# A change to a kernel

A Trainium2 kernel in raw Bass. Each change is traced through the code before it is run; then its result is given, and at the end why.

## The inputs

From the reference program:

~~~python
kernel_name = 'mk_prb_d1_jaxref_r8_80b134'
~~~

The reference program's inputs, by name, type and shape:

~~~text
L0_attn_x: float32 [4, 1024, 128]
L0_attn_wq: float32 [128, 128]
L0_attn_bq: float32 [128]
L0_attn_wk: float32 [128, 128]
L0_attn_bk: float32 [128]
L0_attn_wv: float32 [128, 128]
L0_attn_bv: float32 [128]
L0_attn_wo: float32 [128, 128]
L0_attn_bo: float32 [128]
L0_ffn_norm_scale: float32 [128]
L0_ffn_gate_w: float32 [32, 128]
L0_ffn_gate_b: float32 [32]
L0_ffn_w1: float32 [32, 256, 128]
L0_ffn_b1: float32 [32, 256]
L0_ffn_w2: float32 [32, 128, 128]
L0_ffn_b2: float32 [32, 128]
~~~

## The kernel

This version passes the check below. Parts that the changes do not touch are left out, as marked.

~~~python
from contextlib import ExitStack
import concourse.bass as bass
from concourse import mybir
F32 = mybir.dt.float32
BF16 = mybir.dt.bfloat16
I32 = mybir.dt.int32
U32 = mybir.dt.uint32
ALU = mybir.AluOpType
ACT = mybir.ActivationFunctionType
AX = mybir.AxisListType
P = 128
D = 128
BATCHES = 4
SEQ = 1024
TOKENS = BATCHES * SEQ
TILES = TOKENS // P
BT = SEQ // P
E = 32
K = 4
CAP = TOKENS + P
SLOT_TILES = 160
ROW = D + 2
DEST, WEIGHT = D, D + 1
# ... lines 24 to 29 stand in the diff
UNSEEN = -1.0e30
LIMIT, ALPHA = 7.0, 1.702
EPS = 1e-5
# ... lines 33 to 40 stand in the diff
PT_AT = [0, 2, 4, 6, 8, 9, 10, 11, 12]
def layer(nc, x, wqkv, bq, bk, bv, wo, bo, norm_scale, gate_wT, gate_b, experts, b2, out):
    slots = nc.dram_tensor("slots", [DUMMY + P, ROW], F32).ap()
    parts = nc.dram_tensor("parts", [TOKENS * K, D], F32).ap()
    plan_dram = nc.dram_tensor("plan", [2 * P, 2], I32).ap()
    ctx = ExitStack()
    with ctx:
        def sb(name, shape, dt=F32):
            return ctx.enter_context(nc.sbuf_tensor(name, shape, dt))
        def sem(name):
            return ctx.enter_context(nc.semaphore(name))
        xs = sb("xs", [P, TILES, D])
        wqkv_s = sb("wqkv_s", [P, 3, D])
        wo_s = sb("wo_s", [P, D])
        wvo_s = sb("wvo_s", [P, D])
        bias_s = sb("bias_s", [P, 4])
# ... lines 57 to 59 left out
        gate_raw = sb("gate_raw", [P, E])
        gate_s = sb("gate_s", [P, E])
        b2_s = sb("b2_s", [E + 1, D])
        ident = sb("ident", [P, P])
        earlier = sb("earlier", [P, P], BF16)
        ones_bf = sb("ones_bf", [P, P], BF16)
        ones2 = sb("ones2", [P, 2])
        iota_e = sb("iota_e", [P, E])
        iota_i = sb("iota_i", [P, E], I32)
        ident_bf = sb("ident_bf", [P, P], BF16)
        unseen = sb("unseen", [P, 2 * P], BF16)
        cap_mask = sb("cap_mask", [P, P])
        extra = sb("extra", [P, 1])
        id_i = sb("id_i", [P, SPREAD], I32)
        ids = sb("ids", [P, SPREAD])
        tile_no_i = sb("tile_no_i", [P, 2], I32)
        tile_no = sb("tile_no", [P, 2])
        pad_rows = sb("pad_rows", [P, ROW])
        bnst = sb("bnst", [P, BT, 6])
# ... lines 79 to 87 stand in the diff
        rs_b = sb("rs_b", [P, BT])
        xnT = sb("xnT", [P, SEQ])
        qT = sb("qT", [P, SEQ])
        kT = sb("kT", [P, SEQ])
        v = sb("v", [P, BT, D])
        lg = sb("lg", [P, BT, E])
        mx = sb("mx", [P, BT, 8])
        mi = sb("mi", [P, BT, 8], U32)
        dlt = sb("dlt", [P, BT, K])
        ex = sb("ex", [P, BT, K])
        esum = sb("esum", [P, BT])
        erec = sb("erec", [P, BT])
        wk = sb("wk", [P, BT, K])
        idxf = sb("idxf", [P, BT, K])
        elg = sb("elg", [P, BT, E])
# ... lines 103 to 120 left out
        nt_i = sb("nt_i", [P, E], I32)
        nt_s = sb("nt_s", [P, E], I32)
# ... lines 123 to 131 left out
        plan = sb("plan_s", [P, 2, 2], I32)
        plan_row = sb("plan_row", [1, 4 * P], I32)
        pad_at = sb("pad_at", [P, E], I32)
        wx = sb("wx", [P, U, WCOLS])
        xg = sb("xg", [P, U, ROW])
# ... lines 137 to 148 left out
        big = ctx.enter_context(nc.psum_tensor("big", [P, 2, 1024], F32))
        mid = ctx.enter_context(nc.psum_tensor("mid", [P, 2, 512], F32))
        o_ps_t = ctx.enter_context(nc.psum_tensor("o_ps_t", [P, 512], F32))
# ... lines 152 to 154 left out
        x_loaded = [sem(f"x_loaded{b}") for b in range(BATCHES)]
        const_loaded = sem("const_loaded")
        pool_const = sem("pool_const")
# ... lines 158 to 174 left out
        tile_in = [sem(f"tile_in{u}") for u in range(U)]
        xg_ps, xg_done, h_ps, g_done = sem("xg_ps"), sem("xg_done"), sem("h_ps"), sem("g_done")
        b1p_done, l_done, sl_done, hw_done = sem("b1p_done"), sem("l_done"), sem("sl_done"), sem("hw_done")
        y_ps, y_done = sem("y_ps"), sem("y_done")
# ... lines 179 to 186 left out
        def upto(eng, s, n):
            if not isinstance(n, int) or n > 0:
                eng.wait_ge(s, n + 1)
        def bcast(ap, shape):
            return ap.broadcast_to(shape)
        @block.sync
        def _(sp):
            x_v = x.rearrange("(i p) d -> p i d", p=P)
            sp.dma_start(xs[:, 0:BT, :], x_v[:, 0:BT, :]).then_inc(x_loaded[0], 16)
            sp.dma_start(wqkv_s[:], wqkv).then_inc(const_loaded, 16)
            sp.dma_start(bias_s[:, 0:1], bq).then_inc(const_loaded, 16)
            sp.dma_start(bias_s[:, 1:2], bk).then_inc(const_loaded, 16)
            sp.dma_start(bias_s[:, 2:3], norm_scale).then_inc(const_loaded, 16)
            sp.dma_start(gate_raw[:], gate_wT).then_inc(const_loaded, 16)
            sp.dma_start(gate_b_b[:], gate_b.partition_broadcast(P)).then_inc(const_loaded, 16)
            sp.dma_start(bias_s[:, 3:4], bv).then_inc(const_loaded, 16)
# ... lines 203 to 208 stand in the diff
                for g in range(2):
                    sp.wait_ge(scattered[g], 16 * HALF * (c + 1))
                    sp.sem_inc(pay_free, 1)
            sp.wait_ge(planned, PLAN)
            sp.dma_start(plan_dram.rearrange("(q p) c -> p q c", p=P), plan[:]).then_inc(plan_out, 16)
            sp.wait_ge(pool_const, PAD_READY)
            sp.dma_start(slots[DUMMY:DUMMY + P, :], pad_rows[:]).then_inc(padded, 16)
            sp.wait_ge(plan_out, 16)
            sp.dma_start(plan_row[:], plan_dram.rearrange("(a n) c -> a (n c)", a=1)).then_inc(plan_back, 16)
            pad_reg = [sp.alloc_register(f"pad_reg{n}") for n in range(PADS)]
            with sp.Fori(0, E // PADS) as t:
                sp.reg_load(pad_reg, pad_at[0:1, bass.ds(t * PADS, PADS)])
                for r in pad_reg:
                    sp.dma_start(slots[bass.ds(sp.snap(r, min_val=0, max_val=DUMMY - P), P), :], pad_rows[:])\
# ... lines 223 to 244 stand in the diff
            out_v = out.rearrange("(i p) d -> p i d", p=P)
            n_chunks = TILES // CH
            for q in range(n_chunks + LB - 1):
                if q < n_chunks:
                    if q >= LB:
                        sp.wait_ge(summed, 3 * (q - LB) + 1)
                    sp.dma_start(yl[:, q % LB].rearrange("p i k d -> p i (k d)"),
                                 parts_v[:, q * CH:(q + 1) * CH, :]).then_inc(sum_in[q % LB], 16)
                k = q - LB + 1
                if k >= 0:
                    sp.wait_ge(summed, 3 * k + 3)
                    sp.dma_start(out_v[:, k * CH:(k + 1) * CH, :], xs[:, k * CH:(k + 1) * CH, :]).then_inc(stored, 16)
            sp.wait_ge(stored, 16 * n_chunks)
        @block.gpsimd
        def _(pool):
            made = [0]
            def const(ins, then=True):
                made[0] += 1
                ins.then_inc(pool_const, 1)
                if then:
                    pool.wait_ge(pool_const, made[0])
            const(pool.memset(ident[:], 0.0))
            const(pool.affine_select(out=ident[:], in_=ident[:], compare_op=ALU.not_equal, fill=1.0, base=0,
                                     pattern=[[-1, P]], channel_multiplier=1), False)
            const(pool.memset(ident_bf[:], 0.0))
            const(pool.affine_select(out=ident_bf[:], in_=ident_bf[:], compare_op=ALU.not_equal, fill=1.0, base=0,
                                     pattern=[[-1, P]], channel_multiplier=1), False)
            const(pool.memset(ones_bf[:], 1.0))
            const(pool.affine_select(out=earlier[:], in_=ones_bf[:], compare_op=ALU.is_gt, fill=0.0, base=0,
                                     pattern=[[1, P]], channel_multiplier=-1), False)
            const(pool.iota(iota_i[:], [[1, E]], base=0, channel_multiplier=0), False)
            const(pool.iota(id_i[:], [[K * P, BT], [1, K]], base=0, channel_multiplier=K), False)
            const(pool.iota(tile_no_i[:], [[P, 2]], base=0, channel_multiplier=1), False)
            const(pool.memset(cap_mask[:], 3.0e38))
            const(pool.affine_select(out=cap_mask[:], in_=cap_mask[:], compare_op=ALU.is_ge, fill=MASKED, base=-2,
                                     pattern=[[1, P]], channel_multiplier=-1), False)
            const(pool.memset(unseen[:], 0.0))
            const(pool.affine_select(out=unseen[:], in_=unseen[:], compare_op=ALU.is_ge, fill=UNSEEN, base=-2,
                                     pattern=[[1, 2 * P]], channel_multiplier=-1), False)
            const(pool.memset(vs_pad[:], 0.0), False)
            const(pool.memset(bv_last[:], 0.0), False)
            const(pool.memset(extra[:], float(SEQ - P)))
            const(pool.affine_select(out=extra[:], in_=extra[:], compare_op=ALU.is_ge, fill=0.0, base=-(P - 2),
                                     pattern=[[0, 1]], channel_multiplier=1), False)
            const(pool.memset(pad_rows[:], 0.0), False)
            const(pool.memset(one_row[:], 1.0))
            const(pool.iota(pad_rows[:, DEST:DEST + 1].bitcast(I32), [[0, 1]], base=NOWHERE, channel_multiplier=0))
            assert made[0] == PAD_READY
            slot_limit = pool.to_reg(DUMMY - 1)
            part_limit = pool.to_reg(TOKENS * K - 1)
            with pool.Fori(0, BATCHES) as c:
                for g in range(2):
                    upto(pool, pay_done, BT * c + 4 * g + 4)
                    pool.sem_inc(pool_go, 1)
                    upto(pool, route, ROUTE * c + POS_AT[g])
                    pool.sem_inc(pool_go, 1)
                    for n in range(HALF * g, HALF * g + HALF):
                        pool.indirect_dma_start(slots, bass.IndirectOffsetOnAxis(pos[:, n:n + 1], 0),
                                                pay[:, n, :], None, bounds_check=slot_limit, oob_is_err=False)\
                            .then_inc(scattered[g], 16)
            with pool.Fori(0, SLOT_TILES // U) as it:
                for u in range(U):
                    upto(pool, y_done, it * U + u + 1)
                    pool.sem_inc(pool_go, 1)
                    pool.indirect_dma_start(parts, bass.IndirectOffsetOnAxis(xg[:, u, DEST:DEST + 1].bitcast(U32), 0),
# ... lines 310 to 312 left out
        def _(pe):
            pe.wait_ge(const_loaded, 16 * NCONST)
            pe.wait_ge(pool_const, PAD_READY)
            pe.wait_ge(dve_const, DVE_CONST)
            head_start(pe, xnT_ps, lg_ps, qk_ps, v_ps, rank_ps, s_ps, pt_ps, o_ps, vs_ps, ct_ps, b2_ps, xg_ps, h_ps, y_ps)
            def rows_T(r):
                upto(pe, pt_done, 12 * r - 10)
                for g in range(2):
                    upto(pe, xn_done, BT * r + 4 * (g + 1))
                    for j in range(4):
                        last = pe.transpose(mid[:, g, P * j:P * j + P], xn[:, 4 * g + j, :], ident[:])
                    last.then_inc(xnT_ps, 1)
            def logits(r):
                upto(pe, xnT_done, 2 * r + 2)
                upto(pe, route, ROUTE * r - ROUTE + RANKS_READ)
                for j in range(BT):
                    last = pe.matmul(lg_ps_v[:, j, :], xnT[:, P * j:P * j + P], gate_s[:], start=True, stop=True)
                last.then_inc(lg_ps, 1)
            def ranks(r):
                upto(pe, route, ROUTE * r + MEMBER)
                pe.matmul(rank_ps_v, ones_bf[:], bcast(seen[:].unsqueeze(1), [P, BT, E]), start=True, stop=False)
                for j in range(BT - 1):
                    pe.matmul(rank_ps_v[:, j + 1:BT, :], ones_bf[:],
                              bcast(member[:, j, :].unsqueeze(1), [P, BT - 1 - j, E]), start=False, stop=False)
                pe.matmul(rank_ps_v, earlier[:], member[:], start=False, stop=True).then_inc(rank_ps, 1)
            def comb_T(c):
                upto(pe, route, ROUTE * c + COMB)
                for g in range(2):
                    upto(pe, p_done, BT * c + 3 + g)
                    for j in range(4):
                        last = pe.transpose(big[:, g, 512 + P * j:512 + P * j + P], comb[:, 4 * g + j, :], ident[:])
                    last.then_inc(ct_ps, 1)
            def expert_bias(c):
                for g in range(2):
                    upto(pe, ct_done, 2 * c + g + 1)
                    for j in range(4):
                        last = pe.matmul(big[:, g, 512 + P * j:512 + P * j + P],
                                         combT[:, P * (4 * g + j):P * (4 * g + j + 1)], b2_s[:], start=True, stop=True)
                    last.then_inc(b2_ps, 1)
            def project_qk(r, g):
                for w in range(2):
                    if g == 0:
                        upto(pe, b2_added, 2 * r - 1 + w)
                    else:
                        upto(pe, qk_done, 4 * r + 1 + w)
                    pe.matmul(big[:, w, 512:1024], wqkv_s[:, w, :], xnT[:, 512 * g:512 * g + 512],
                              start=True, stop=True).then_inc(qk_ps, 1)
            def project_v(r):
                for g in range(2):
                    upto(pe, pt_done, 12 * r - 12 + (PT_AT[4], 12)[g])
                    for j in range(4):
                        last = pe.matmul(mid[:, 1 - g, P * j:P * j + P],
                                         xnT[:, P * (4 * g + j):P * (4 * g + j + 1)], wvo_s[:],
                                         start=True, stop=True)
                    last.then_inc(v_ps, 1)
            def scores(c, i):
# ... lines 369 to 374 left out
                for a in range(0, w, 512):
                    n = min(512, w - a)
                    last = pe.matmul(big[:, i % 2, a:a + n], qT[:, P * i:P * i + P],
                                     kT[:, P * i + a:P * i + a + n], start=True, stop=(a > 0 or i == BT - 1))
                if i < BT - 1:
                    last = pe.matmul(big[:, i % 2, 0:2 * P], ident_bf[:], unseen[:], start=False, stop=True)
                last.then_inc(s_ps, 1)
            def transpose_probs(c, i, r):
# ... lines 383 to 387 left out
                if i == 1 and r is not None:
                    upto(pe, xnT_done, 2 * r + 2)
                nb = BT - i
                for m in range((nb + 3) // 4):
                    for j in range(4 * m, min(nb, 4 * m + 4)):
                        last = pe.transpose(mid[:, m, P * (j % 4):P * (j % 4) + P],
                                            prob[:, i % 2, P * j:P * j + P], ident[:])
                    last.then_inc(pt_ps, 1)
            def sum_values(c):
                upto(pe, acc_done, BT * c)
                for j in range(BT - 1):
                    last = pe.matmul(o_ps_t[:, 0:2], v[:, j, :], ones2[:], start=(j == 0), stop=(j == BT - 2))
                last.then_inc(vs_ps, 1)
            def values(c, i):
# ... lines 402 to 407 left out
                for j in range(nb):
                    last = pe.matmul(o_ps_t[:, 0:D], probT[:, i % 2, P * j:P * j + P], v[:, i + j, :],
                                     start=(j == 0), stop=(j == nb - 1 and i < BT - 1))
                if i == BT - 1:
                    last = pe.matmul(o_ps_t[:, 0:D], vs_pad[:], ident[:], start=False, stop=True)
                last.then_inc(o_ps, 1)
            def attend(c, r):
                for i in range(BT):
                    transpose_probs(c, i, r)
                    if i == 0 and r is None:
                        upto(pe, route, ROUTE * BATCHES)
# ... lines 419 to 427 left out
                    if r is not None:
                        if i == 0:
                            rows_T(r)
                        if i == 1:
                            logits(r)
                        if i == RANK_STEP:
                            ranks(r)
                        if i in (6, 7):
                            project_qk(r, i - 6)
                    if i >= 1:
                        values(c, i - 1)
                values(c, BT - 1)
                if r is not None:
                    project_v(r)
                    scores(r, 0)
                    scores(r, 1)
            pe.matmul(o_ps_t[:, 0:D], wqkv_s[:, 2, :], wo_s[:], start=True, stop=True)
# ... lines 445 to 455 stand in the diff
                attend(c, c + 1)
            attend(BATCHES - 1, None)
# ... lines 458 to 495 stand in the diff
            act.wait_ge(dve_const, DVE_CONST)
            head_start(act, v_done, vs_done, xnT_done, rs_done, tt_done, qk_done, ex_done, pay_done, p_done, pt_done, ct_done, xg_done, sl_done, y_done)
            def rows_T(r):
                for g in range(2):
                    upto(act, xnT_ps, 2 * r + g + 1)
                    act.copy(xnT[:, 512 * g:512 * g + 512], mid[:, g, :]).then_inc(xnT_done, 1)
            def row_scales(r):
                act.copy(rs_b[:], stat[:, 2, bass.ds(r * BT, BT)]).then_inc(rs_done, 1)
            def rms_rows(r):
                upto(act, rs_done, r + 1)
                upto(act, pay_done, BT * r)
                for j in range(BT):
                    act.activation(tt[:, j, :], xn[:, j, :], ACT.Copy, scale=rs_b[:, j:j + 1]).then_inc(tt_done, 1)
            def payload(r, g, free):
                if free is not None:
# ... lines 511 to 515 left out
            def top_exp(r):
                upto(act, route, ROUTE * r + DLT)
# ... lines 518 to 524 left out
            def qk(c, g, w):
                upto(act, qk_ps, 4 * c + 2 * g + w + 1)
                act.activation((qT, kT)[w][:, 512 * g:512 * g + 512], big[:, w, 512:1024], ACT.Identity,
                               bias=(bq_scaled[:, 0:1], bias_s[:, 1:2])[w], scale=(SCALE, 1.0)[w]).then_inc(qk_done, 1)
# ... lines 529 to 549 left out
            def attend(c, r):
                for i in range(BT):
                    if i + 1 < BT:
                        exps(c, i + 1)
                    if i == 3 and r is not None:
# ... lines 555 to 560 left out
                    if r is not None:
# ... lines 562 to 571 left out
                if r is not None:
                    v_in(r)
                    exps(r, 0)
                    payload(r, 1, 2 * c + 2)
            rows_T(0)
            row_scales(0)
            rms_rows(0)
            for g in range(2):
                for w in range(2):
                    qk(0, g, w)
            v_in(0)
            top_exp(0)
            payload(0, 0, None)
            payload(0, 1, None)
            exps(0, 0)
            with act.Fori(0, BATCHES - 1) as c:
                attend(c, c + 1)
            attend(BATCHES - 1, None)
# ... lines 590 to 632 stand in the diff
            dve.wait_ge(dve_const, n_const[0])
            const(dve.memset(comb[:, :, E:E + 1], 1.0))
            n_stat = [0]
            def stat_step(ins, wait=True):
                n_stat[0] += 1
# ... lines 638 to 653 stand in the diff
                    for j in range(BT):
                        stat_step(dve.bn_stats(bnst[:, j, :], xs[:, b * BT + j, :]), j == BT - 1)
                    for j in range(BT):
# ... lines 657 to 671 stand in the diff
                upto(dve, route, ROUTE * r + k)
            def normalise(r):
                dve.tensor_copy(st_b[:], stat[:, :, bass.ds(r * BT, BT)]).then_inc(st_done, 1)
                upto(dve, st_done, r + 1)
                upto(dve, tt_done, BT * r)
                for j in range(BT):
                    dve.tensor_scalar(xn[:, j, :], xs[:, bass.ds(r * BT + j, 1), :].rearrange("p a d -> p (a d)"),
                                      st_b[:, 0, j:j + 1], st_b[:, 1, j:j + 1], ALU.subtract, ALU.mult)\
                       .then_inc(xn_done, 1)
            def start_output(r):
                upto(dve, xn_done, BT * r + BT)
                rows = xs[:, bass.ds(r * BT, BT), :]
                dve.tensor_tensor(rows, rows, xn[:], ALU.add).then_inc(base_done, 1)
            def gate(r):
                upto(dve, lg_ps, r + 1)
                dve.tensor_tensor(lg[:], lg_ps_v, bcast(st_b[:, 2, :].unsqueeze(2), [P, BT, E]), ALU.mult)\
                   .then_inc(lg_done, 1)
                upto(dve, lg_done, 2 * r + 1)
                dve.tensor_tensor(lg[:], lg[:], bcast(gate_b_b[:].unsqueeze(1), [P, BT, E]), ALU.add)\
                   .then_inc(lg_done, 1)
            def top(r):
# ... lines 693 to 696 left out
            def top_index(r):
# ... lines 698 to 707 left out
            def one_hot(r):
                own(r, 3)
                dve.tensor_tensor(onehot[:], bcast(iota_e[:].unsqueeze(1), [P, SPREAD, E]),
                                  bcast(idxf[:].rearrange("p j k -> p (j k)").unsqueeze(2), [P, SPREAD, E]),
                                  ALU.is_equal).then_inc(route, 1)
            def members(r):
                own(r, 4)
                hot = onehot[:].rearrange("p (j k) e -> p j k e", k=K)
                dve.tensor_tensor(pairs[:], hot[:, :, 0:2, :], hot[:, :, 2:4, :], ALU.add).then_inc(route, 1)
                own(r, 5)
                dve.tensor_tensor(member[:], pairs[:, :, 0, :], pairs[:, :, 1, :], ALU.add).then_inc(route, 1)
            def members_sum(r):
                own(r, 6)
                dve.tensor_reduce(seen_add[:], member[:].rearrange("p j e -> p e j"), AX.X, ALU.add)\
                   .then_inc(route, 1)
            def slot_ranks(r):
                own(r, 7)
                upto(dve, rank_ps, r + 1)
                dve.tensor_tensor(cw[:].rearrange("p (j k) e -> p j k e", k=K),
                                  onehot[:].rearrange("p (j k) e -> p j k e", k=K),
                                  bcast(rank_ps_v.unsqueeze(2), [P, BT, K, E]), ALU.mult).then_inc(route, 1)
                dve.tensor_tensor(seen[:], seen[:], seen_add[:], ALU.add).then_inc(route, 1)
                own(r, 8)
                dve.tensor_reduce(rank[:], cw[:], AX.X, ALU.add).then_inc(route, 1)
            def weights(r):
                upto(dve, ex_done, 2 * r + 2)
                dve.tensor_reduce(esum[:], ex[:], AX.X, ALU.add).then_inc(route, 1)
                own(r, 11)
                dve.reciprocal(erec[:], esum[:]).then_inc(route, 1)
                own(r, 12)
                dve.tensor_tensor(wk[:], ex[:], bcast(erec[:].unsqueeze(2), [P, BT, K]), ALU.mult)\
                   .then_inc(route, 1)
# ... lines 740 to 749 stand in the diff
                                  wk[:].rearrange("p j k -> p (j k)")[:, n].unsqueeze(2), 1.0 / ALPHA, None, ALU.mult)\
# ... lines 751 to 757 stand in the diff
            def add_bias(c, g):
                upto(dve, b2_ps, 2 * c + g + 1)
                if g == 0:
                    upto(dve, acc_done, BT * c + 4)
                rows = xs[:, bass.ds(c * BT + 4 * g, 4), :]
                dve.tensor_tensor(rows, rows, big[:, g, 512:1024].rearrange("p (j d) -> p j d", d=D), ALU.add)\
                   .then_inc(b2_added, 1)
            def row_max(c, i):
                w = SEQ - P * i
                upto(dve, s_ps, BT * c + i + 1)
                if i == BT - 1:
                    dve.tensor_tensor(big[:, i % 2, 0:P], big[:, i % 2, 0:P], cap_mask[:], ALU.min)\
                       .then_inc(masked, 1)
                    upto(dve, masked, c + 1)
                dve.tensor_reduce(neg_m[:, i:i + 1], big[:, i % 2, 0:w], AX.X, ALU.max, negate=True).then_inc(smax, 1)
            def add_attention(c, k):
                if k == 0:
                    upto(dve, base_done, c + 1)
                if k >= 4:
                    upto(dve, b2_added, 2 * c + 2)
                upto(dve, o_ps, BT * c + k + 1)
                if k == BT - 1:
                    dve.tensor_tensor(rsum[:, k:k + 1], rsum[:, k:k + 1], extra[:], ALU.add).then_inc(den_done, 1)
                    upto(dve, den_done, (BT + 1) * c + BT)
                dve.reciprocal(rden[:, k:k + 1], rsum[:, k:k + 1]).then_inc(den_done, 1)
                upto(dve, den_done, (BT + 1) * c + k + (2 if k == BT - 1 else 1))
                row = xs[:, bass.ds(c * BT + k, 1), :].rearrange("p a d -> p (a d)")
                dve.scalar_tensor_tensor(row, o_ps_t[:, 0:D], rden[:, k:k + 1], row, ALU.mult, ALU.add)\
                   .then_inc(acc_done, 1)
# ... lines 787 to 793 stand in the diff
                    if i == 0:
                        for step in between.get(i, []):
                            step(r)
                    if i + 2 < BT:
                        row_max(c, i + 2)
                    if i > 0:
                        for step in between.get(i, []):
                            step(r)
                    if i == 5:
                        add_bias(c, 0)
                        add_bias(c, 1)
                    if i >= 1:
                        add_attention(c, i - 1)
                    if i == 7 and r is not None:
                        address(r, 0, 2 * c + 1)
                add_attention(c, BT - 1)
                if r is not None:
# ... lines 811 to 816 stand in the diff
                ins.then_inc(planned, 1)
                dve.wait_ge(planned, n_plan[0])
            def make_plan():
                dve.wait_ge(cnt_ps, 1)
                plan_step(dve.tensor_copy(cnt[:], rt_ps_t[:, 0:E]))
                plan_step(dve.tensor_scalar(nt_i[:], cnt[:], float(P - 1), None, ALU.add))
                plan_step(dve.tensor_scalar(nt_s[:], nt_i[:], 7, None, ALU.logical_shift_right))
                plan_step(dve.tensor_copy(nt[:], nt_s[:]))
                plan_step(dve.tensor_tensor_scan(ct[:], one_row[:], nt[:], 0.0, ALU.mult, ALU.add))
                plan_step(dve.tensor_tensor(ge[:], bcast(ct[:].unsqueeze(1), [P, 2, E]),
                                            bcast(tile_no[:].unsqueeze(2), [P, 2, E]), ALU.is_le))
                plan_step(dve.tensor_reduce(eidx[:], ge[:], AX.X, ALU.add))
                plan_step(dve.tensor_tensor(gt[:], ge[:], bcast(nt[:].unsqueeze(1), [P, 2, E]), ALU.mult))
                plan_step(dve.tensor_reduce(excl[:], gt[:], AX.X, ALU.add))
                plan_step(dve.tensor_tensor(loc[:], tile_no[:], excl[:], ALU.subtract))
                plan_step(dve.tensor_scalar(row_f[:], eidx[:], float(CAP), None, ALU.mult))
                plan_step(dve.scalar_tensor_tensor(loc[:], loc[:], float(P), row_f[:], ALU.mult, ALU.add))
                plan_step(dve.tensor_scalar(plan[:, :, 0], eidx[:], float(E - 1), None, ALU.min))
                plan_step(dve.tensor_scalar(plan[:, :, 1], loc[:], float(DUMMY), None, ALU.min))
# ... lines 836 to 861 stand in the diff
            attend(BATCHES - 1, None)
            def tile_HW(it, u):
# ... lines 864 to 870 stand in the diff
                n = it * U + u
# ... lines 872 to 894 stand in the diff
                dve.tensor_tensor(ya[:, q % 2], y[:, :, 0:2, :], y[:, :, 2:4, :], ALU.add).then_inc(summed, 1)
                dve.wait_ge(summed, 3 * q + 1)
                dve.tensor_tensor(yb[:, q % 2], ya[:, q % 2, :, 0, :], ya[:, q % 2, :, 1, :], ALU.add).then_inc(summed, 1)
                dve.wait_ge(summed, 3 * q + 2)
                rows = xs[:, q * CH:(q + 1) * CH, :]
                dve.tensor_tensor(rows, rows, yb[:, q % 2], ALU.add).then_inc(summed, 1)
                dve.wait_ge(summed, 3 * q + 3)
PAD_READY = 20
DVE_CONST = 10
def kernel(**inputs):
    import numpy as np
    import concourse.bacc as bacc
    from concourse.bass_utils import run_bass_kernel_spmd
    a = {n.replace("L0_attn_", "").replace("L0_ffn_", "f_"): np.asarray(v) for n, v in inputs.items()}
    w1 = a["f_w1"].reshape(E, D, 2, D)
    b1 = a["f_b1"].reshape(E, D, 2)
    experts = np.concatenate([w1[:, :, 0].transpose(0, 2, 1), w1[:, :, 1].transpose(0, 2, 1),
                              a["f_w2"].transpose(0, 2, 1), b1], axis=2)
    arrays = {
# ... lines 914 to 917 left out
        "gate_wT": a["f_gate_w"].T, "gate_b": a["f_gate_b"], "experts": experts, "b2": a["f_b2"],
# ... lines 919 to 925 left out
    return r.results[0]["out"].reshape(BATCHES, SEQ, D)
~~~

## The check

Each version is built for the chip and then run in the instruction-level simulator with its race detector on. The run must end, and the outputs must be finite and agree with the reference within bounds. A version can fail by a data race, a semaphore race, a deadlock, NaN or inf, wrong values, a read of memory that it has not written, or a refusal by the build. The simulator fills memory that was never written with NaN and refuses most reads of bytes that still belong to an earlier tile.

## Change 1, to the kernel above

~~~diff
--- before.py
+++ after.py
@@ -24,6 +24,7 @@
 NOWHERE = 1 << 20
 DUMMY = E * CAP
 WCOLS = 3 * D + 2
+AHEAD = 7
 U = 16
 SCALE = float(D) ** -0.5
 MASKED = -1.0e9
@@ -33,8 +34,8 @@
 SPREAD = K * BT
 HALF = SPREAD // 2
 ROUTE = 23
-DLT, MEMBER, RANKS_READ, COMB = 2, 6, 8, 15
-POS_AT = [19, 23]
+DLT, MEMBER, RANKS_READ, COMB = 2, 6, 8, 23
+POS_AT = [17, 21]
 RANK_STEP = 5
 PADS = 8
 PLAN = 15
@@ -79,9 +80,9 @@
         mv = sb("mv", [P, TILES, 2])
         stat = sb("stat", [P, 3, TILES])
         nv = sb("nv", [P, 2, TILES])
-        nh = sb("nh", [P, TILES])
-        nu = sb("nu", [P, TILES])
-        nbits = sb("nbits", [P, TILES], I32)
+        nh = sb("nh", [P, 2, TILES])
+        nu = sb("nu", [P, 2, TILES])
+        nbits = sb("nbits", [P, 2, TILES], I32)
         st_b = sb("st_b", [P, 3, BT])
         xn = sb("xn", [P, BT, D])
         tt = sb("tt", [P, BT, D])
@@ -203,6 +204,7 @@
             sp.dma_start(wo_s[:], wo).then_inc(const_loaded, 16)
             sp.dma_start(b2_s[0:E, :], b2).then_inc(const_loaded, 16)
             sp.dma_start(b2_s[E:E + 1, :], bo).then_inc(const_loaded, 16)
+            sp.wait_ge(x_loaded[0], 16)
             for b in range(1, BATCHES):
                 sp.dma_start(xs[:, b * BT:(b + 1) * BT, :], x_v[:, b * BT:(b + 1) * BT, :]).then_inc(x_loaded[b], 16)
             for c in range(BATCHES - 1):
@@ -223,22 +225,26 @@
                       .then_inc(padded, 16)
             sp.wait_ge(plan_back, 16)
             sp.wait_ge(padded, 16 * (E + 1))
+            plan_reg = [sp.alloc_register(f"plan_reg{n}") for n in range(2 * U)]
+            def load_weights(u):
+                sp.dma_start(wx[:, u, :], experts[bass.ds(sp.snap(plan_reg[2 * u], min_val=0, max_val=E - 1), 1), :, :]
+                             .rearrange("a p n -> (a p) n")).then_inc(tile_in[u], 16)
+            def load_rows(u):
+                sp.dma_start(xg[:, u, :], slots[bass.ds(sp.snap(plan_reg[2 * u + 1], min_val=0, max_val=DUMMY), P), :])\
+                  .then_inc(tile_in[u], 16)
+            sp.reg_load(plan_reg, plan_row[0:1, 0:2 * U])
+            for u in range(U):
+                load_weights(u)
             for g in range(2):
                 sp.wait_ge(scattered[g], 16 * HALF * BATCHES)
-            plan_reg = [sp.alloc_register(f"plan_reg{n}") for n in range(2 * U)]
-            def load_turn(it, first):
+            for u in range(U):
+                load_rows(u)
+            with sp.Fori(1, SLOT_TILES // U) as it:
                 sp.reg_load(plan_reg, plan_row[0:1, bass.ds(it * (2 * U), 2 * U)])
                 for u in range(U):
-                    if not first:
-                        sp.wait_ge(returned[u], 16 * it)
-                    e = sp.snap(plan_reg[2 * u], min_val=0, max_val=E - 1)
-                    at = sp.snap(plan_reg[2 * u + 1], min_val=0, max_val=DUMMY)
-                    sp.dma_start(xg[:, u, :], slots[bass.ds(at, P), :]).then_inc(tile_in[u], 16)
-                    sp.dma_start(wx[:, u, :], experts[bass.ds(e, 1), :, :].rearrange("a p n -> (a p) n"))\
-                      .then_inc(tile_in[u], 16)
-            load_turn(0, True)
-            with sp.Fori(1, SLOT_TILES // U) as it:
-                load_turn(it, False)
+                    sp.wait_ge(returned[u], 16 * it)
+                    load_rows(u)
+                    load_weights(u)
             for u in range(U):
                 sp.wait_ge(returned[u], 16 * (SLOT_TILES // U))
             parts_v = parts.rearrange("(i p k) d -> p i (k d)", p=P, k=K)
@@ -445,11 +451,11 @@
             pe.matmul(o_ps_t[0:E + 1, D:2 * D], bv_last[:], wo_s[:], start=True, stop=True).then_inc(w_ps, 1)
             rows_T(0)
             logits(0)
-            for g in range(2):
-                project_qk(0, g)
+            project_qk(0, 0)
+            ranks(0)
+            project_qk(0, 1)
             pe.wait_ge(w_done, 2)
             project_v(0)
-            ranks(0)
             scores(0, 0)
             scores(0, 1)
             with pe.Fori(0, BATCHES - 1) as c:
@@ -458,38 +464,35 @@
             def tile_T(it, u):
                 n = it * U + u
                 pe.wait_ge(tile_in[u], 32 * it + 32)
-                upto(pe, xg_done, n - 1 if u >= 1 else it * U)
+                upto(pe, xg_done, n - 1)
                 pe.transpose(big[:, u % 2, 0:P], xg[:, u, 0:D], ident[:]).then_inc(xg_ps, 1)
             def tile_H(it, u):
                 n = it * U + u
                 upto(pe, xg_done, n + 1)
-                upto(pe, l_done, n - 1 if u >= 1 else it * U)
+                upto(pe, l_done, n - 1)
                 pe.matmul(big[:, u % 2, 512:512 + P], wx[:, u, 0:D], xgT[:, u % 2, :], start=True, stop=True)
                 pe.matmul(big[:, u % 2, 512 + P:512 + 2 * P], wx[:, u, D:2 * D], xgT[:, u % 2, :],
                           start=True, stop=True).then_inc(h_ps, 1)
             def tile_Y(it, u):
                 n = it * U + u
                 upto(pe, hw_done, n + 1)
-                upto(pe, y_done, n - 1 if u >= 1 else it * U)
+                upto(pe, y_done, n - 1)
                 pe.matmul(mid[:, u % 2, 0:D], hw[:, u % 2, :], wx[:, u, 2 * D:3 * D],
                           start=True, stop=True).then_inc(y_ps, 1)
             upto(pe, p_done, BT * BATCHES)
             upto(pe, pt_done, 12 * BATCHES)
-            turns = SLOT_TILES // U
-            for u in range(3):
-                tile_T(0, u)
-                if u >= 1:
-                    tile_H(0, u - 1)
-            def turn(it, last):
+            def step(it, u):
+                for stage, ahead in ((tile_T, 7), (tile_H, 5), (tile_Y, 1)):
+                    n = it * U + u + ahead if isinstance(it, int) else None
+                    if n is None or 0 <= n < SLOT_TILES:
+                        stage(it + (u + ahead) // U, (u + ahead) % U)
+            for u in range(-AHEAD, 0):
+                step(0, u)
+            with pe.Fori(0, SLOT_TILES // U - 1) as it:
                 for u in range(U):
-                    if not (last and u + 3 >= U):
-                        tile_T(it + (u + 3) // U, (u + 3) % U)
-                    if not (last and u + 2 >= U):
-                        tile_H(it + (u + 2) // U, (u + 2) % U)
-                    tile_Y(it, u)
-            with pe.Fori(0, turns - 1) as it:
-                turn(it, False)
-            turn(turns - 1, True)
+                    step(it, u)
+            for u in range(U):
+                step(SLOT_TILES // U - 1, u)
         @block.scalar
         def _(act):
             act.wait_ge(const_loaded, 16 * NCONST)
@@ -590,43 +593,36 @@
             def tile_X(it, u):
                 n = it * U + u
                 upto(act, xg_ps, n + 1)
-                upto(act, h_ps, n - 1 if u >= 1 else it * U)
+                upto(act, h_ps, n - 1)
                 act.activation(xgT[:, u % 2, :], big[:, u % 2, 0:P], ACT.Copy, scale=bias_s[:, 2:3]).then_inc(xg_done, 1)
             def tile_S(it, u):
                 n = it * U + u
                 upto(act, g_done, n + 1)
-                upto(act, hw_done, n - 1 if u >= 1 else it * U)
+                upto(act, hw_done, n - 1)
                 act.activation(sl[:, u % 2, :], hg[:, u % 2, :], ACT.Silu, scale=ALPHA).then_inc(sl_done, 1)
             def tile_E(it, u):
                 n = it * U + u
                 upto(act, y_ps, n + 1)
                 act.activation(ye[:, u, :], mid[:, u % 2, 0:D], ACT.Copy, scale=xg[:, u, WEIGHT:WEIGHT + 1])\
                    .then_inc(y_done, 1)
-            turns = SLOT_TILES // U
-            for u in range(3):
-                tile_X(0, u)
-                if u >= 1:
-                    tile_S(0, u - 1)
-            def turn(it, last):
+            def step(it, u):
+                for stage, ahead in ((tile_X, 6), (tile_S, 3), (tile_E, 0)):
+                    n = it * U + u + ahead if isinstance(it, int) else None
+                    if n is None or 0 <= n < SLOT_TILES:
+                        stage(it + (u + ahead) // U, (u + ahead) % U)
+            for u in range(-AHEAD, 0):
+                step(0, u)
+            with act.Fori(0, SLOT_TILES // U - 1) as it:
                 for u in range(U):
-                    if not (last and u + 3 >= U):
-                        tile_X(it + (u + 3) // U, (u + 3) % U)
-                    if not (last and u + 2 >= U):
-                        tile_S(it + (u + 2) // U, (u + 2) % U)
-                    tile_E(it, u)
-            with act.Fori(0, turns - 1) as it:
-                turn(it, False)
-            turn(turns - 1, True)
+                    step(it, u)
+            for u in range(U):
+                step(SLOT_TILES // U - 1, u)
         @block.vector
         def _(dve):
             n_const = [0]
             def const(ins):
                 n_const[0] += 1
                 ins.then_inc(dve_const, 1)
-            dve.wait_ge(pool_const, PAD_READY)
-            const(dve.tensor_copy(iota_e[:], iota_i[:]))
-            const(dve.tensor_copy(ids[:], id_i[:]))
-            const(dve.tensor_copy(tile_no[:], tile_no_i[:]))
             const(dve.memset(ones2[:], 1.0))
             const(dve.memset(seen[:], 0.0))
             const(dve.memset(comb[:], 0.0))
@@ -638,16 +634,6 @@
                 ins.then_inc(stats, 1)
                 if wait:
                     dve.wait_ge(stats, n_stat[0])
-            def inv_sqrt(dst, a, cols):
-                bits, half, t = nbits[:, cols], nh[:, cols], nv[:, 0, cols]
-                stat_step(dve.tensor_scalar(bits, a.bitcast(I32), -0.5, float(0x5F3759DF), ALU.mult, ALU.add), False)
-                stat_step(dve.tensor_scalar(half, a, -0.5, None, ALU.mult))
-                guess = bits.bitcast(F32)
-                for step in range(3):
-                    stat_step(dve.tensor_tensor(t, guess, guess, ALU.mult))
-                    stat_step(dve.tensor_tensor(t, t, half, ALU.mult))
-                    stat_step(dve.scalar_tensor_tensor(dst, t, 1.5, guess, ALU.add, ALU.mult))
-                    guess = dst
             def moments(b0, b1):
                 for b in range(b0, b1):
                     dve.wait_ge(x_loaded[b], 16)
@@ -657,15 +643,21 @@
                         stat_step(dve.bn_aggr(mv[:, b * BT + j, :], bnst[:, j, :]), j == BT - 1)
             def scales(b0, b1):
                 cols = slice(b0 * BT, b1 * BT)
-                a, var = nu[:, cols], mv[:, cols, 1]
+                var, a, a_rms = mv[:, cols, 1], nu[:, 0, cols], nu[:, 1, cols]
                 stat_step(dve.tensor_copy(stat[:, 0, cols], mv[:, cols, 0]), False)
                 stat_step(dve.tensor_scalar(a, var, EPS, None, ALU.add))
-                inv_sqrt(stat[:, 1, cols], a, cols)
-                t = nv[:, 1, cols]
-                stat_step(dve.tensor_tensor(t, stat[:, 1, cols], stat[:, 1, cols], ALU.mult))
-                stat_step(dve.tensor_tensor(t, t, var, ALU.mult))
-                stat_step(dve.tensor_scalar(a, t, EPS, None, ALU.add))
-                inv_sqrt(stat[:, 2, cols], a, cols)
+                stat_step(dve.reciprocal(nh[:, 0, cols], a), False)
+                stat_step(dve.scalar_tensor_tensor(a_rms, a, EPS, var, ALU.mult, ALU.add))
+                stat_step(dve.tensor_tensor(a_rms, a_rms, nh[:, 0, cols], ALU.mult))
+                a2, bits, half, t, dst = nu[:, :, cols], nbits[:, :, cols], nh[:, :, cols], nv[:, :, cols], stat[:, 1:3, cols]
+                stat_step(dve.tensor_scalar(bits, a2.bitcast(I32), -0.5, float(0x5F3759DF), ALU.mult, ALU.add), False)
+                stat_step(dve.tensor_scalar(half, a2, -0.5, None, ALU.mult))
+                guess = bits.bitcast(F32)
+                for _ in range(3):
+                    stat_step(dve.tensor_tensor(t, guess, guess, ALU.mult))
+                    stat_step(dve.tensor_tensor(t, t, half, ALU.mult))
+                    stat_step(dve.scalar_tensor_tensor(dst, t, 1.5, guess, ALU.add, ALU.mult))
+                    guess = dst
             head_start(dve, xn_done, base_done, st_done, lg_done, top_done, route, masked, smax,
                        den_done, acc_done, b2_added, g_done, b1p_done, l_done, hw_done)
             def own(r, k):
@@ -740,10 +732,11 @@
             def combine(r):
                 dve.tensor_tensor(elg[:], elg[:], bcast(erec[:].unsqueeze(2), [P, BT, E]), ALU.mult)\
                    .then_inc(route, 1)
-                own(r, 14)
+                own(r, 22)
                 dve.tensor_tensor(comb[:, :, 0:E], elg[:], member[:], ALU.mult).then_inc(route, 1)
             def address(r, g, free):
                 n = slice(HALF * g, HALF * g + HALF)
+                own(r, 13)
                 if free is not None:
                     dve.wait_ge(pay_free, free)
                 dve.tensor_scalar(pay[:, n, WEIGHT:WEIGHT + 1],
@@ -751,7 +744,7 @@
                    .then_inc(route, 1)
                 dve.tensor_copy(pay[:, n, DEST:DEST + 1].bitcast(I32), ids[:, n].unsqueeze(2))\
                    .then_inc(route, 1)
-                own(r, 17 + 4 * g)
+                own(r, 15 + 4 * g)
                 dve.tensor_scalar(ids[:, n], ids[:, n], float(K * SEQ), None, ALU.add).then_inc(route, 1)
                 dve.scalar_tensor_tensor(pos[:, n], idxf[:].rearrange("p j k -> p (j k)")[:, n], float(CAP),
                                          rank[:, n], ALU.mult, ALU.add).then_inc(route, 1)
@@ -787,7 +780,7 @@
             def attend(c, r):
                 between = {
                     0: [normalise], 1: [gate, top], 2: [top_index, one_hot], 3: [members, members_sum],
-                    4: [start_output], 6: [slot_ranks, weights], 7: [combine]} if r is not None else {}
+                    4: [start_output], 6: [slot_ranks, weights]} if r is not None else {}
                 if r is None:
                     make_plan()
                 for i in range(BT):
@@ -811,6 +804,7 @@
                     row_max(r, 0)
                     row_max(r, 1)
                     address(r, 1, 2 * c + 2)
+                    combine(r)
             n_plan = [0]
             def plan_step(ins):
                 n_plan[0] += 1
@@ -836,26 +830,32 @@
                 plan_step(dve.scalar_tensor_tensor(pad_at[:], iota_e[:], float(CAP), cnt[:], ALU.mult, ALU.add))
                 assert n_plan[0] == PLAN
             moments(0, 1)
+            dve.wait_ge(pool_const, PAD_READY)
+            const(dve.tensor_copy(iota_e[:], iota_i[:]))
+            const(dve.tensor_copy(ids[:], id_i[:]))
+            const(dve.tensor_copy(tile_no[:], tile_no_i[:]))
             scales(0, 1)
             normalise(0)
             dve.wait_ge(const_loaded, 16 * NCONST)
+            const(dve.tensor_scalar(gate_s[:], gate_raw[:], bias_s[:, 2:3], None, ALU.mult))
             const(dve.tensor_scalar(bq_scaled[:], bias_s[:, 0:1], SCALE, None, ALU.mult))
-            const(dve.tensor_scalar(gate_s[:], gate_raw[:], bias_s[:, 2:3], None, ALU.mult))
             const(dve.tensor_copy(bv_last[:, E:E + 1], bias_s[:, 3:4]))
             assert n_const[0] == DVE_CONST
+            moments(1, 2)
+            for step in (gate, top, top_index, one_hot, members, members_sum):
+                step(0)
             dve.wait_ge(w_ps, 1)
             dve.tensor_copy(wvo_s[:], o_ps_t[:, 0:D]).then_inc(w_done, 1)
             dve.tensor_tensor(b2_s[:], b2_s[:], o_ps_t[0:E + 1, D:2 * D], ALU.add).then_inc(w_done, 1)
-            moments(1, BATCHES)
-            for step in (gate, top, top_index, one_hot, members, members_sum):
-                step(0)
-            for step in (slot_ranks, weights, combine):
+            for step in (slot_ranks, weights):
                 step(0)
             address(0, 0, None)
             address(0, 1, None)
+            combine(0)
             row_max(0, 0)
             row_max(0, 1)
             start_output(0)
+            moments(2, BATCHES)
             scales(1, BATCHES)
             with dve.Fori(0, BATCHES - 1) as c:
                 attend(c, c + 1)
@@ -864,7 +864,7 @@
                 n = it * U + u
                 upto(dve, sl_done, n + 1)
                 upto(dve, l_done, n + 1)
-                upto(dve, y_ps, n - 1 if u >= 1 else it * U)
+                upto(dve, y_ps, n - 1)
                 dve.scalar_tensor_tensor(hw[:, u % 2, :], hl[:, u % 2, :], 1.0 - LIMIT, sl[:, u % 2, :],
                                          ALU.max, ALU.mult).then_inc(hw_done, 1)
             def tile_G(it, u):
@@ -872,23 +872,25 @@
                 upto(dve, h_ps, n + 1)
                 dve.tensor_scalar(b1p[:, u:u + 1], wx[:, u, 3 * D + 1:3 * D + 2], 1.0, None, ALU.add)\
                    .then_inc(b1p_done, 1)
-                upto(dve, sl_done, n - 1 if u >= 1 else it * U)
+                upto(dve, sl_done, n - 1)
                 dve.tensor_scalar(hg[:, u % 2, :], big[:, u % 2, 512:512 + P], wx[:, u, 3 * D:3 * D + 1], LIMIT,
                                   ALU.add, ALU.min).then_inc(g_done, 1)
                 upto(dve, b1p_done, n + 1)
+                upto(dve, hw_done, n - 1)
                 dve.tensor_scalar(hl[:, u % 2, :], big[:, u % 2, 512 + P:512 + 2 * P], b1p[:, u:u + 1],
                                   1.0 + LIMIT, ALU.add, ALU.min).then_inc(l_done, 1)
-            turns = SLOT_TILES // U
-            for u in range(2):
-                tile_G(0, u)
-            def turn(it, last):
+            def step(it, u):
+                for stage, ahead in ((tile_HW, 2), (tile_G, 4)):
+                    n = it * U + u + ahead if isinstance(it, int) else None
+                    if n is None or 0 <= n < SLOT_TILES:
+                        stage(it + (u + ahead) // U, (u + ahead) % U)
+            for u in range(-AHEAD, 0):
+                step(0, u)
+            with dve.Fori(0, SLOT_TILES // U - 1) as it:
                 for u in range(U):
-                    tile_HW(it, u)
-                    if not (last and u + 2 >= U):
-                        tile_G(it + (u + 2) // U, (u + 2) % U)
-            with dve.Fori(0, turns - 1) as it:
-                turn(it, False)
-            turn(turns - 1, True)
+                    step(it, u)
+            for u in range(U):
+                step(SLOT_TILES // U - 1, u)
             for q in range(TILES // CH):
                 dve.wait_ge(sum_in[q % LB], 16 * (q // LB + 1))
                 y = yl[:, q % LB]
~~~

### Trace

1. Hunks in order.
- Constants: `AHEAD = 7`, `COMB` 15→23, `POS_AT` [19,23]→[17,21].
- Buffers: `nh`, `nu`, `nbits` become [P,2,TILES], 384 bytes more per partition.
- SP: a wait on `x_loaded[0]` before the later x loads. First-turn weights go out before the `scattered` waits, rows after them (`wx`, `xg`, `tile_in`).
- PE start: `ranks(0)` moves between the two `project_qk`, before `w_done`.
- PE, ACT and DVE expert phase: new `step` schedules, waits uniformly `n - 1`, and a new `hw_done` wait in `tile_G`.
- DVE: three const copies move after `moments(0,1)`. `scales` does both inverse roots together. `combine` moves after `address(.,1)`, and `own` numbers change. `moments` splits into 0, 1, 2..3, and `w_done` comes after `members_sum`.

2. Are the `route` counts right? `one_hot` is increment 4, `members` 5 and 6, `members_sum` 7, `slot_ranks` 8, 9, 10, `weights` 11, 12, 13. `address(r,0)` now waits `own(r, 13)` (wk ready), gives 14 and 15, waits `own(r, 15)`, then gives ids 16 and pos 17 = `POS_AT[0]`. `address(r,1)` gives 18 and 19, waits 19, then gives 20 and 21 = `POS_AT[1]`. `combine` gives 22, waits `own(r, 22)`, gives 23 = `COMB`. The total is 23 = `ROUTE`; `MEMBER` 6 and `RANKS_READ` 8 keep their meaning.

3. Does the late `combine` lose an operand? It reads `elg`, `erec` and `member`. `weights` waited `ex_done` 2r+2 and `own(r, 12)`. `top_index(r+1)` overwrites `elg` on DVE behind its `top_done` wait, and ACT writes `elg` for r+1 only after `upto(act, route, ROUTE * r + DLT)`, which counts all 23 of the previous batch. `members(r+1)` writes `member` behind `own(.,5)`, also past that count. For `comb`, the previous batch's transposes must be finished: `add_bias(c, g)` waits `b2_ps`, reached through `ct_done` and `ct_ps`, at i == 5, and `combine(c+1)` comes at the turn's end. Closed by `upto(dve, b2_ps, 2 * c + g + 1)`. `comb_T(c)` waits route 23c+23, given before DVE enters `attend(c, ...)`, with no wait on PE in between other than the scores PE has already issued.

4. Consts on DVE. `dve.wait_ge(dve_const, n_const[0])` now sees 3 (ones2, seen, comb), and the comb column follows as 4. Then come iota_e, ids, tile_no (7) and gate_s, bq_scaled, bv_last (10), matching `DVE_CONST`. Their sources from Pool are behind `dve.wait_ge(pool_const, PAD_READY)`.
The Trainium skill (VectorE: DVE Perf Modes) warns that a same-engine read after write is not made safe by the DRAIN. DVE no longer waits directly for iota_e. Who orders it before `one_hot(0)`? `gate(0)` waits `lg_ps`, raised by PE only after `pe.wait_ge(dve_const, DVE_CONST)`, so all ten consts have finished. `ids` and `tile_no` are read later still. This closes.

5. Start-up waits. DVE: moments(0), scales(0), normalise(0), consts, moments(1), gate through members_sum, then `w_ps`, the two `w_done`, slot_ranks, weights. PE: w products, rows_T, logits, project_qk(0,0), ranks(0) (route 6), project_qk(0,1) (`qk_done` 1 and 2), `w_done` 2, project_v. ACT: rows_T, scales, rms, four qk, v_in, top_exp.
Can these close a circle? `weights` needs ex_done, which needs v_in, which needs project_v, which needs `w_done`, and DVE gives that before `slot_ranks`. `ranks(0)` needs only `members`, which need `lg_ps`. ACT's third qk waits for PE past `ranks(0)`, which nothing of ACT after its `rows_T(0)` holds. No cycle. The o_ps_t bank is untouched by PE until `pe.wait_ge(w_done, 2)`. The rank matmuls write after route 6, when the logits have been read by `gate`.

6. `moments` and `scales`. Each `moments` batch waits its last bn_stats and last bn_aggr, so `bnst` reuse is ordered. `moments(2, BATCHES)` reads xs tiles 16..31, while `start_output(0)` writes tiles 0..7. `scales(1, BATCHES)` runs after all moments and before `normalise(1)`.
Inside `scales`: a = var+EPS is waited. The reciprocal is unwaited, but the next waited step counts it too. a_rms = a·EPS+var, then times 1/a, gives var/a+EPS, the old second argument up to rounding. `half` overwrites `nh[:, 0]` after its reader was waited. `a2`, `bits`, `half`, `t` and `dst` are all [P,2,n]: `stat[:, 1:3, cols]` has rows 1 and 2 as nu rows 0 and 1. Three Newton steps remain. The operands are SBUF fp32 or int32 starting at partition 0; EPS and 1.5 are immediates. Nothing illegal appears.

7. SP. Weights of the first turn go into `wx`, which no one used before. The registers come from `plan_row[0:1, 0:2 * U]` after `plan_back`. Rows follow `scattered[g]` ≥ 16·16·4 = 1024 and `padded`. Two DMAs share `tile_in[u]`, a known hazard for partial counts, but PE waits 32·it+32, the full sum of both. The following pair is issued only after `returned[u]` ≥ 16·it, so early increments cannot fill the count. That wait follows E, hence Y, G and H of the old tile, protecting `wx`, `xg` and `ye`. Register count is unchanged: 8 plus 32.

8. Step ranges. Prologue u=-7: only T(0). u=-5: T2, H0. u=-1: T6, H4, Y0; ACT X5, S2; DVE HW1, G3. Fori turn 0, u=0: T7, H5, Y1, X6, S3, E0, HW2, G4. At turn 8, u=15: n reaches 143+7=150 < 160. Last turn, it=9: T stops at u=8 (n=159), E runs to u=15. Every tile is visited once per stage. At wrap u=9, `tile_T(it+1, 0)` has n = 16·(it+1), parity 0 after 15, so alternation holds.

9. Two-deep buffers under the `n - 1` waits. `upto(s, n-1)` waits the value n, which is the head start plus tiles 0..n-2. T(n) overwrites the transpose bank after X(n-2). H(n) follows G(n-2) through `l_done`. X(n) follows H(n-2), S(n) follows HW(n-2), HW(n) follows Y(n-2), Y(n) follows E(n-2). G(n) writes hg after S(n-2).
G(n) writes hl after G(n-1) and with HW(n-1) still to come, as before. Is hl[n%2] still wanted? Its old reader is HW(n-2), issued earlier in the same step and waited by `upto(dve, hw_done, n - 1)`. HW(n-1) uses the other half. Closed.

10. Deadlock in the new order, with tile n at step: T n-7, X n-6, H n-5, G n-4, S n-3, HW n-2, Y n-1, E n. T(n) needs X(n-2) from step n-8. H(n) needs X(n) and G(n-2), both step n-6. G(n) needs H(n) and S(n-2), both step n-5. S(n) needs G(n) and HW(n-2), both step n-4. HW(n) needs S(n) and Y(n-2), step n-3. Y(n) needs HW(n) and E(n-2), step n-2. All lie in earlier steps. The reload of tile n needs E(n-16), at step n-16, before T at n-7.

11. Entry from attention. T(0) and T(1) follow `p_done` 32, and Y(0) writes mid after `pt_done` 48. H(0) writes a bank that `add_bias(3, 0)` reads; the wait in `values` that would order it lies in left-out, unchanged lines, and H(0) follows the same waits as before. No printed line shows a fault there.

12. Weighing: counts, ranges and cycles all close. The riskiest access is the hl write four tiles ahead, covered by the new `hw_done` wait; next is the unwaited iota_e copy, closed through PE's `dve_const` wait and `lg_ps`. The forecast is that the version passes.

Verdict before the run: it passes the check (chance of passing: 91 in 100).

### Result

The version passed the check.

## Why change 1 passed

A near version deadlocked:

~~~text
DeadlockException: Deadlock detected!
simulate(): machine quiescent with 16 timeline(s) still parked — deadlock:
  Core 0: DVE waits for an instruction of its own.
  The program has branches, so an instruction said to be still to come may never run.
  Core 0: DVE is stuck at I-3346 (TensorScalarPtr, kernel.py:880): hw_done (Sem176) is 16 and must be >= 17. DVE I-3171 (TensorScalarPtr, kernel.py:868) adds 1 on each pass of its loop, and DVE is stuck in that loop at I-3346; 29 more instructions would add to it.
[cut]
~~~

From that version to this one (the hunks that bear on the fault; 4 others are left out):

~~~diff
--- before.py
+++ after.py
@@ -873,9 +873,9 @@
                 dve.tensor_scalar(b1p[:, u:u + 1], wx[:, u, 3 * D + 1:3 * D + 2], 1.0, None, ALU.add)\
                    .then_inc(b1p_done, 1)
-                upto(dve, sl_done, n - 1 if u >= 1 else it * U)
+                upto(dve, sl_done, n - 1)
                 dve.tensor_scalar(hg[:, u % 2, :], big[:, u % 2, 512:512 + P], wx[:, u, 3 * D:3 * D + 1], LIMIT,
                                   ALU.add, ALU.min).then_inc(g_done, 1)
                 upto(dve, b1p_done, n + 1)
-                upto(dve, hw_done, n - 1 if u >= 1 else it * U)
+                upto(dve, hw_done, n - 1)
                 dve.tensor_scalar(hl[:, u % 2, :], big[:, u % 2, 512 + P:512 + 2 * P], b1p[:, u:u + 1],
                                   1.0 + LIMIT, ALU.add, ALU.min).then_inc(l_done, 1)
~~~

The easiest place to break was the new wait in `tile_G`, where DVE waits on its own `hw_done`. `step` issues `tile_HW` two tiles ahead and then `tile_G` four ahead. G(n) therefore follows HW(n-2), and HW(n-1) comes only in the next step. `upto` waits for its argument plus one, the extra one being the head start. `upto(dve, hw_done, n - 1)` thus asks for value n, meaning HW(0) to HW(n-2), all already issued. That is exactly the last reader of the `hl` half being overwritten.

The near version used `n - 1 if u >= 1 else it * U`. For tile 16, u is 0, so it asked for 17, which includes HW(15). Only HW(0) to HW(14) had been issued, giving 1 + 15 = 16. The message says this: `hw_done` "is 16 and must be >= 17", "DVE waits for an instruction of its own". HW(15) stands behind the stuck instruction in DVE's own order.

The other u = 0 waits asked for one tile more than reuse needs, but from another engine's stream at a reachable step; by hand count they close, and that is not run separately. The old kernel had no `hw_done` wait in `tile_G`; its `tile_HW(it, u)` stood before the `tile_G` two tiles on, and the wait `upto(dve, b1p_done, n + 1)` there, on a DVE instruction issued after that `tile_HW`, covered it. The deciding rule comes from the code and the message: an in-order engine cannot wait for its own later increment.

On a chip. No chip run of this version is shown, and a pass in the simulator leaves that open.

The trace in hindsight. The forecast was right. Step 9 decided it: HW(n-2) is "issued earlier in the same step", and the wait asks for no more. Step 10 lists the cross-engine needs but omits this self-wait from its deadlock count, so the deadlock case rests on step 9; it also omits X(n)'s needs, T(n) and H(n-2), both at step n-7, and E(n)'s need, Y(n) at step n-1, which close. Step 5 on the rank and logits banks rests on left-out declarations. Step 11 rests on left-out lines in `values` for the order between `add_bias(3, 0)` and H(0). The pass settles both doubts for the simulator only.

To carry over. When a software pipeline's stage distances change, count for each wait on an engine's own semaphore which increments that engine has already issued, above all at the wrap tile (u = 0) where a special case may ask for one tile more.
